# A change to a kernel

A Trainium2 kernel in raw Bass. Each change is traced through the code before it is run; then its result is given, and at the end why.

## The reference

~~~python
import numpy as np
import jax
import jax.numpy as jnp
def _softmax(x, axis=-1):
    return jax.nn.softmax(x, axis=axis)
def _gelu(x):
    return jax.nn.gelu(x, approximate=True)
def _silu(x):
    return jax.nn.silu(x)
def _sigmoid(x):
    return jax.nn.sigmoid(x)
def _layernorm(x, axis=-1, eps=1e-05):
    m = jnp.mean(x, axis=axis, keepdims=True)
    v = jnp.var(x, axis=axis, keepdims=True)
    return (x - m) / jnp.sqrt(v + eps)
def _scatter_add(tgt, idx, src, axis=0):
    return tgt.at[idx].add(src)
def _segment_sum(src, seg, n):
    return jax.ops.segment_sum(src, seg, n)
kernel_name = 'mk_rec_standalone_d1_rec_r8_12985b'
def setup_inputs(seed: int=0):
    np.random.seed(seed)
    _w = jnp.asarray
    def _rec_inputs():
        import jax
        import jax.numpy as jnp
        _rk = jax.random.key(seed)
        r_ids = jax.random.randint(jax.random.fold_in(_rk, 1), (512, 32, 20), 0, 12500, jnp.int32)
        r_lengths = jax.random.randint(jax.random.fold_in(_rk, 2), (512, 32), 0, 21, jnp.int32)
        return (r_ids, r_lengths)
    r_ids, r_lengths = _rec_inputs()
    def _L0_rec_setup():
        import jax, jax.numpy as jnp
        import numpy as np
        B, F, V, L, E = (512, 32, 12500, 20, 64)
        key = jax.random.key(seed)
        k1, k2, k3 = jax.random.split(key, 3)
        ids = jax.random.randint(k1, (B, F, L), 0, V, dtype=jnp.int64)
        lengths = jax.random.randint(k2, (B, F), 0, L + 1, dtype=jnp.int64)
        tables = jax.random.normal(k3, (F, V, E), dtype=jnp.float32) * 0.02
        return {'ids': ids, 'lengths': lengths, 'tables': tables}
    _L0_rec_all = _L0_rec_setup()
    _L0_rec_in = {k: v for k, v in _L0_rec_all.items() if k in ('tables',)}
    del _L0_rec_all
    return {'r_ids': r_ids, 'r_lengths': r_lengths, 'L0_rec_tables': _L0_rec_in['tables']}
def reference(r_ids, r_lengths, L0_rec_tables):
    import jax
    import jax.numpy as jnp
    def _L0_rec_ref(ids, lengths, tables):
        import jax, jax.numpy as jnp
        import numpy as np
        B, F, V, L, E = (512, 32, 12500, 20, 64)
        F_, V_, E_ = tables.shape
        Bq, _, L_ = ids.shape
        flat = tables.reshape(F_ * V_, E_)
        offs = jnp.arange(F_, dtype=ids.dtype)[None, :, None] * V_
        emb = flat[ids + offs]
        mask = (jnp.arange(L_) < lengths[..., None]).astype(emb.dtype)
        pooled = jnp.einsum('bfle,bfl->bfe', emb, mask)
        out = pooled.reshape(Bq, F_ * E_)
        return jnp.nan_to_num(out)
    y = _L0_rec_ref(r_ids, r_lengths, L0_rec_tables)
    return y
_drawn_inputs = setup_inputs
def setup_inputs(seed=0):
    import zlib
    import numpy as np
    out = dict(_drawn_inputs(seed))
    spreads = {}
    factors = {}
    for name, (base, spread) in spreads.items():
        noise = np.random.default_rng([zlib.crc32(name.encode()), seed]).standard_normal(out[name].shape)
        drawn = base * np.exp(spread * noise) if base else spread * noise
        out[name] = jnp.asarray(drawn.astype(out[name].dtype))
    for name, factor in factors.items():
        out[name] = (out[name] * factor).astype(out[name].dtype)
    return out
~~~

## The kernel

This version passes the check below.

~~~python
from contextlib import ExitStack
import concourse.bass as bass
from concourse import mybir
P = 128
SLOTS = 4
SKIP = 1 << 22
FMAX = 3.4028234663852886e38
ALU = mybir.AluOpType
F32 = mybir.dt.float32
I32 = mybir.dt.int32
AX_X = mybir.AxisListType.X
def build_embedding_bag(nc, ids, lengths, tables, out):
    B, F, L = ids.shape
    _, V, E = tables.shape
    BLOCKS = B // P
    TILES = BLOCKS * F
    STEPS = TILES // SLOTS
    assert B % P == 0 and F % SLOTS == 0 and F * V + SKIP < 1 << 24
    table_rows = tables.rearrange("f v e -> (f v) e")
    ids_rows = ids.rearrange("(k p) f l -> p k (f l)", p=P)
    length_rows = lengths.rearrange("(k p) f -> p k f", p=P)
    out_rows = out.rearrange("(k p) n -> k p n", p=P)
    with ExitStack() as ctx:
        def sb(name, shape, dt):
            return ctx.enter_context(nc.sbuf_tensor(name, shape, dt))
        def sem(name):
            return ctx.enter_context(nc.semaphore(name))
        id_tile = sb("id_tile", [P, BLOCKS, F * L], I32)
        len_tile = sb("len_tile", [P, BLOCKS, F], I32)
        first_row = sb("first_row", [P, F, L], I32)
        position = sb("position", [P, F, L], I32)
        masked = sb("masked", [P, F, L], I32)
        row_of = sb("row_of", [P, TILES, L], I32)
        row_now = sb("row_now", [P, SLOTS, L], I32)
        rows = sb("rows", [P, SLOTS, L * E], F32)
        pooled = sb("pooled", [P, BLOCKS, F * E], F32)
        clamped = sb("clamped", [P, F * E], F32)
        is_number = sb("is_number", [P, F * E], I32)
        result = sb("result", [P, BLOCKS, F * E], F32)
        ids_in = sem("ids_in")
        lengths_in = sem("lengths_in")
        iotas_done = sem("iotas_done")
        index_step = sem("index_step")
        buffer_ready = [sem(f"buffer_ready{s}") for s in range(SLOTS)]
        rows_in = [sem(f"rows_in{s}") for s in range(SLOTS)]
        fill_begun = sem("fill_begun")
        pooled_done = sem("pooled_done")
        clean_step = sem("clean_step")
        block_done = sem("block_done")
        stored = sem("stored")
        block = ctx.enter_context(nc.Block())
        @block.sync
        def _(sp):
            sp.dma_start(id_tile[:], ids_rows).then_inc(ids_in, 16)
            sp.dma_start(len_tile[:], length_rows).then_inc(lengths_in, 16)
            for k in range(BLOCKS):
                sp.wait_ge(block_done, k + 1)
                sp.dma_start(out_rows[k], result[:, k, :]).then_inc(stored, 16)
            sp.wait_ge(stored, 16 * BLOCKS)
        @block.gpsimd
        def _(pool):
            nc.gpsimd.iota(first_row[:], pattern=[[V, F], [0, L]], base=0, channel_multiplier=0).then_inc(iotas_done, 1)
            nc.gpsimd.iota(position[:], pattern=[[0, F], [1, L]], base=0, channel_multiplier=0).then_inc(iotas_done, 1)
            last_row = pool.to_reg(F * V - 1)
            with pool.Fori(0, STEPS) as step:
                for s in range(SLOTS):
                    pool.wait_ge(buffer_ready[s], step + 1)
                    pool.sem_inc(fill_begun, 1)
                    for l in range(L):
                        nc.gpsimd.indirect_dma_start(
                            out=rows[:, s, l * E:(l + 1) * E], out_offset=None, in_=table_rows,
                            in_offset=bass.IndirectOffsetOnAxis(ap=row_now[:, s, l:l + 1], axis=0),
                            bounds_check=last_row, oob_is_err=False).then_inc(rows_in[s], 16)
        @block.vector
        def _(dve):
            dve.wait_ge(iotas_done, 2)
            dve.wait_ge(ids_in, 16)
            dve.wait_ge(lengths_in, 16)
            n = 0
            for k in range(BLOCKS):
                idx = row_of[:, k * F:(k + 1) * F, :]
                lens = len_tile[:, k, :].unsqueeze(2).to_broadcast([P, F, L])
                nc.vector.tensor_tensor(masked[:], position[:], lens, ALU.is_ge).then_inc(index_step, 1)
                nc.vector.tensor_tensor(idx, id_tile[:, k, :].rearrange("p (f l) -> p f l", l=L), first_row[:],
                                        ALU.add).then_inc(index_step, 1)
                n += 2
                dve.wait_ge(index_step, n)
                nc.vector.scalar_tensor_tensor(out=idx, in0=masked[:], scalar=float(SKIP), in1=idx,
                                               op0=ALU.mult, op1=ALU.add).then_inc(index_step, 1)
                n += 1
                dve.wait_ge(index_step, n)
            for s in range(SLOTS):
                nc.vector.memset(rows[:, s, :], 0.0).then_inc(index_step, 1)
                n += 1
                dve.wait_ge(index_step, n)
                nc.vector.tensor_copy(row_now[:, s, :], row_of[:, s, :]).then_inc(buffer_ready[s], 1)
            def pool_tile(step, s):
                t = step * SLOTS + s
                dve.wait_ge(rows_in[s], (step + 1) * 16 * L)
                nc.vector.tensor_reduce(
                    out=pooled[:].rearrange("p k (f e) -> p (k f) e", e=E)[:, bass.ds(t, 1), :].rearrange("p a e -> p (a e)"),
                    in_=rows[:, s, :].rearrange("p (l e) -> p e l", e=E), axis=AX_X, op=ALU.add).then_inc(pooled_done, 1)
                dve.wait_ge(pooled_done, t + 1)
            with dve.Fori(0, STEPS - 1) as step:
                for s in range(SLOTS):
                    pool_tile(step, s)
                    nc.vector.memset(rows[:, s, :], 0.0).then_inc(index_step, 1)
                    dve.wait_ge(index_step, step * SLOTS + (n + s + 1))
                    nc.vector.tensor_copy(row_now[:, s, :],
                                          row_of[:, bass.ds((step + 1) * SLOTS + s, 1), :].rearrange("p a l -> p (a l)")
                                          ).then_inc(buffer_ready[s], 1)
            for s in range(SLOTS):
                pool_tile(STEPS - 1, s)
            c = 0
            for k in range(BLOCKS):
                nc.vector.memset(result[:, k, :], 0.0).then_inc(clean_step, 1)
                nc.vector.tensor_scalar(clamped[:], pooled[:, k, :], FMAX, -FMAX, ALU.min, ALU.max).then_inc(clean_step, 1)
                nc.vector.tensor_tensor(is_number[:], pooled[:, k, :], pooled[:, k, :], ALU.is_equal).then_inc(clean_step, 1)
                c += 3
                dve.wait_ge(clean_step, c)
                nc.vector.copy_predicated(result[:, k, :], is_number[:], clamped[:]).then_inc(block_done, 1)
                dve.wait_ge(block_done, k + 1)
_INS = ["r_ids", "r_lengths", "L0_rec_tables"]
def kernel(**inputs):
    import numpy as _np
    import concourse.bacc as _bacc
    from concourse import mybir as _mybir
    from concourse.bass_utils import run_bass_kernel_spmd as _run
    nc = _bacc.Bacc("TRN2", target_bir_lowering=False, num_devices=1)
    arrays, args = {}, []
    for name in _INS:
        a = _np.ascontiguousarray(inputs[name])
        arrays[f"in_{name}_dram"] = a
        args.append(nc.dram_tensor(f"in_{name}_dram", a.shape, _mybir.dt.from_np(a.dtype), kind="ExternalInput").ap())
    B, F, _ = inputs["r_ids"].shape
    E = inputs["L0_rec_tables"].shape[2]
    out = nc.dram_tensor("out_0_dram", (B, F * E), _mybir.dt.float32, kind="ExternalOutput").ap()
    build_embedding_bag(nc, *args, out)
    r = _run(nc, [arrays], core_ids=[0])
    return r.results[0]["out_0_dram"]
~~~

## The check

Each version is built for the chip and then run in the instruction-level simulator with its race detector on. The run must end, and the outputs must be finite and agree with the reference within bounds. A version can fail by a data race, a semaphore race, a deadlock, NaN or inf, wrong values, a read of memory that it has not written, or a refusal by the build. The simulator fills memory that was never written with NaN and refuses most reads of bytes that still belong to an earlier tile.

## Change 1, to the kernel above

~~~diff
--- before.py
+++ after.py
@@ -2,139 +2,438 @@
 import concourse.bass as bass
 from concourse import mybir
 P = 128
-SLOTS = 4
+M = 20
+ROUNDS = 4
+TRIO = 3
+GROUP = 2 * TRIO
+SETS = 3
+CHUNKS = 7
+PER_CHUNK = 6
+SLOTS = 3
+CLEAN = 256
+LAG = 2
 SKIP = 1 << 22
 FMAX = 3.4028234663852886e38
+MAGIC = 12582912.0
 ALU = mybir.AluOpType
+ACT = mybir.ActivationFunctionType
 F32 = mybir.dt.float32
+F16 = mybir.dt.float16
+BF16 = mybir.dt.bfloat16
 I32 = mybir.dt.int32
 AX_X = mybir.AxisListType.X
-def build_embedding_bag(nc, ids, lengths, tables, out):
+def geometry(B, V):
+    J = -(-V // P)
+    HALF = B // 2
+    return J, HALF, 1 + CHUNKS * PER_CHUNK
+def build_embedding_bag(nc, ids, lengths, tables, lookup_ids, lookup_lengths, lookup_place, ramps, fold, out):
     B, F, L = ids.shape
     _, V, E = tables.shape
+    J, HALF, GROUPS = geometry(B, V)
+    G = F - M
     BLOCKS = B // P
-    TILES = BLOCKS * F
-    STEPS = TILES // SLOTS
-    assert B % P == 0 and F % SLOTS == 0 and F * V + SKIP < 1 << 24
+    FPR = M // ROUNDS
+    PHASES = 2 * FPR
+    WIDE = J * TRIO
+    JC = J // CHUNKS
+    CE = JC * E
+    PADDED = GROUPS * GROUP
+    PIECES = G * E // CLEAN
+    assert BLOCKS == ROUNDS and M % ROUNDS == 0 and J % CHUNKS == 0 and JC % 2 == 0 and G % SLOTS == 0
+    assert PADDED >= HALF and TRIO * L <= 64 and WIDE <= 512 and HALF <= 256 and 2 * E == P
+    assert (M - 1) * V + J * P <= F * V and F * V + SKIP < 1 << 24
     table_rows = tables.rearrange("f v e -> (f v) e")
-    ids_rows = ids.rearrange("(k p) f l -> p k (f l)", p=P)
-    length_rows = lengths.rearrange("(k p) f -> p k f", p=P)
     out_rows = out.rearrange("(k p) n -> k p n", p=P)
+    half_rows = out.rearrange("(h k p) n -> h p k n", h=2, p=P)
     with ExitStack() as ctx:
         def sb(name, shape, dt):
             return ctx.enter_context(nc.sbuf_tensor(name, shape, dt))
+        def psum(name, shape, dt):
+            return ctx.enter_context(nc.psum_tensor(name, shape, dt))
         def sem(name):
             return ctx.enter_context(nc.semaphore(name))
-        id_tile = sb("id_tile", [P, BLOCKS, F * L], I32)
-        len_tile = sb("len_tile", [P, BLOCKS, F], I32)
-        first_row = sb("first_row", [P, F, L], I32)
-        position = sb("position", [P, F, L], I32)
-        masked = sb("masked", [P, F, L], I32)
-        row_of = sb("row_of", [P, TILES, L], I32)
+        counts = [sb(f"counts{h}", [P, J, PADDED], BF16) for h in range(2)]
+        table = sb("table", [P, 2, J * E], F32)
+        low = sb("low", [P, J * E], BF16)
+        onehot_p = sb("onehot_p", [P, SETS, P], BF16)
+        onehot_j = sb("onehot_j", [P, SETS, WIDE], BF16)
+        ramp = sb("ramp", [P, P + WIDE], F16)
+        place = sb("place", [P, 2], F32)
+        p_of = sb("p_of", [P, M * 2 * GROUPS], F32)
+        j_of = sb("j_of", [P, M * 2 * GROUPS], F32)
+        folder = sb("folder", [P, E], F32)
+        sums_sb = sb("sums_sb", [P, 2, HALF], F32)
+        clean = sb("clean", [P, 2, 2 * E], F32)
+        row_of = sb("row_of", [P, BLOCKS * G + SLOTS, L], I32)
         row_now = sb("row_now", [P, SLOTS, L], I32)
         rows = sb("rows", [P, SLOTS, L * E], F32)
-        pooled = sb("pooled", [P, BLOCKS, F * E], F32)
-        clamped = sb("clamped", [P, F * E], F32)
-        is_number = sb("is_number", [P, F * E], I32)
-        result = sb("result", [P, BLOCKS, F * E], F32)
-        ids_in = sem("ids_in")
-        lengths_in = sem("lengths_in")
+        gathered = sb("gathered", [P, G * E], F32)
+        gathered_clean = sb("gathered_clean", [P, G * E], F32)
+        zero = sb("zero", [P, CLEAN], F32)
+        is_nan = sb("is_nan", [P, CLEAN], I32)
+        N = M * 2 * GROUPS
+        scratch = counts[1][:].rearrange("p a b -> p (a b)").bitcast(I32)
+        at = [0]
+        def piece(n, dt=I32):
+            at[0] += n
+            v = scratch[:, at[0] - n:at[0]]
+            return v if dt == I32 else v.bitcast(dt)
+        look_id, look_len = piece(N), piece(N)
+        work_a, work_b = piece(N, F32), piece(N, F32)
+        id_tile = piece(BLOCKS * G * L).rearrange("p (k n) -> p k n", k=BLOCKS)
+        len_tile = piece(BLOCKS * G).rearrange("p (k n) -> p k n", k=BLOCKS)
+        first_row = piece(G * L).rearrange("p (f l) -> p f l", l=L)
+        position = piece(G * L).rearrange("p (f l) -> p f l", l=L)
+        masked = piece(G * L).rearrange("p (f l) -> p f l", l=L)
+        pairs = [psum(f"pairs{s}", [P, 2, 512], F32) for s in range(SETS)]
+        sums = psum("sums", [P, 2, 256], F32)
+        folded = psum("folded", [P, 2, 256], F32)
+        inputs_in = sem("inputs_in")
+        lookups_in = sem("lookups_in")
+        gather_in = sem("gather_in")
         iotas_done = sem("iotas_done")
-        index_step = sem("index_step")
+        table_in = [sem(f"table_in{c}") for c in range(CHUNKS)]
+        table_landed = sem("table_landed")
+        onehots_ready = [sem(f"onehots_ready{s}") for s in range(SETS)]
+        counted = [sem(f"counted{s}") for s in range(SETS)]
+        set_free = [sem(f"set_free{s}") for s in range(SETS)]
+        rest_done = sem("rest_done")
+        parts_ready = sem("parts_ready")
+        table_used = sem("table_used")
+        sums_done = sem("sums_done")
+        sums_saved = sem("sums_saved")
+        folded_done = sem("folded_done")
+        cleaned = sem("cleaned")
+        stored = [sem(f"stored{h}") for h in range(2)]
+        vec = sem("vec")
+        clean_step = sem("clean_step")
+        buffer_zeroed = sem("buffer_zeroed")
         buffer_ready = [sem(f"buffer_ready{s}") for s in range(SLOTS)]
+        fill_begun = sem("fill_begun")
         rows_in = [sem(f"rows_in{s}") for s in range(SLOTS)]
-        fill_begun = sem("fill_begun")
-        pooled_done = sem("pooled_done")
-        clean_step = sem("clean_step")
-        block_done = sem("block_done")
-        stored = sem("stored")
+        added = sem("added")
+        gathered_ready = sem("gathered_ready")
+        gathered_stored = sem("gathered_stored")
+        def set_of(ph, g):
+            return (ph + g) % SETS
+        def uses(rnd, ph, c, i, s):
+            per_round = sum(set_of(a, g) == s for a in range(PHASES) for g in range(GROUPS))
+            before = sum(set_of(a, g) == s for a in range(ph) for g in range(GROUPS))
+            inside = sum(set_of(ph, g) == s for g in range(1 + i))
+            return rnd * per_round + c * (PER_CHUNK // SETS) + (before + inside)
         block = ctx.enter_context(nc.Block())
         @block.sync
         def _(sp):
-            sp.dma_start(id_tile[:], ids_rows).then_inc(ids_in, 16)
-            sp.dma_start(len_tile[:], length_rows).then_inc(lengths_in, 16)
-            for k in range(BLOCKS):
-                sp.wait_ge(block_done, k + 1)
-                sp.dma_start(out_rows[k], result[:, k, :]).then_inc(stored, 16)
-            sp.wait_ge(stored, 16 * BLOCKS)
+            sp.dma_start(look_id, lookup_ids).then_inc(lookups_in, 16)
+            sp.dma_start(look_len, lookup_lengths).then_inc(lookups_in, 16)
+            sp.dma_start(ramp[:], ramps).then_inc(inputs_in, 16)
+            sp.dma_start(place[:], lookup_place).then_inc(inputs_in, 16)
+            sp.dma_start(folder[:], fold).then_inc(inputs_in, 16)
+            def load(f, c, wait=True):
+                if wait and c == CHUNKS - 1:
+                    sp.wait_ge(sums_done, 2 * f)
+                elif wait:
+                    sp.wait_ge(table_used, (f - 1) * (CHUNKS - 1) + (c + 1))
+                src = table_rows[bass.ds(f * V, J * P), :].rearrange("(p j) e -> p (j e)", j=J)
+                sp.dma_start(table[:, 0, c * CE:(c + 1) * CE], src[:, c * CE:(c + 1) * CE]).then_inc(table_in[c], 16)
+            def report(f, c):
+                sp.wait_ge(table_in[c], f * 16 + 16)
+                sp.sem_inc(table_landed, 1)
+            def store(f, h):
+                sp.wait_ge(cleaned, 2 * f + (h + 1))
+                dst = half_rows[h][:, :, bass.ds(f * E, E)]
+                sp.dma_start(dst, clean[:, h, :].rearrange("p (k e) -> p k e", e=E)).then_inc(stored[h], 16)
+            for c in range(CHUNKS):
+                load(0, c, wait=False)
+            for c in range(CHUNKS):
+                report(0, c)
+            with sp.Fori(1, M) as f:
+                for c in range(CHUNKS):
+                    load(f, c)
+                    if c:
+                        report(f, c - 1)
+                report(f, CHUNKS - 1)
+                store(f - 1, 0)
+                store(f - 1, 1)
+            store(M - 1, 0)
+            store(M - 1, 1)
+            for h in range(2):
+                sp.wait_ge(stored[h], 16 * M)
         @block.gpsimd
         def _(pool):
-            nc.gpsimd.iota(first_row[:], pattern=[[V, F], [0, L]], base=0, channel_multiplier=0).then_inc(iotas_done, 1)
-            nc.gpsimd.iota(position[:], pattern=[[0, F], [1, L]], base=0, channel_multiplier=0).then_inc(iotas_done, 1)
+            nc.gpsimd.iota(first_row, pattern=[[V, G], [0, L]], base=M * V, channel_multiplier=0).then_inc(iotas_done, 1)
+            nc.gpsimd.iota(position, pattern=[[0, G], [1, L]], base=0, channel_multiplier=0).then_inc(iotas_done, 1)
             last_row = pool.to_reg(F * V - 1)
-            with pool.Fori(0, STEPS) as step:
-                for s in range(SLOTS):
-                    pool.wait_ge(buffer_ready[s], step + 1)
+            with pool.Fori(0, ROUNDS) as rnd:
+                for t in range(G):
+                    s = t % SLOTS
+                    pool.wait_ge(buffer_ready[s], rnd * (G // SLOTS) + (t // SLOTS + 1))
                     pool.sem_inc(fill_begun, 1)
                     for l in range(L):
                         nc.gpsimd.indirect_dma_start(
                             out=rows[:, s, l * E:(l + 1) * E], out_offset=None, in_=table_rows,
                             in_offset=bass.IndirectOffsetOnAxis(ap=row_now[:, s, l:l + 1], axis=0),
                             bounds_check=last_row, oob_is_err=False).then_inc(rows_in[s], 16)
+        @block.scalar
+        def _(act):
+            ids_rows = ids[:, M:F, :].rearrange("(k p) f l -> p k (f l)", p=P)
+            len_rows = lengths[:, M:F].rearrange("(k p) f -> p k f", p=P)
+            act.dma_start(id_tile, ids_rows).then_inc(gather_in, 16)
+            act.dma_start(len_tile, len_rows).then_inc(gather_in, 16)
+            def save_counts(rnd, ph, c, i):
+                s = set_of(ph, i + 1)
+                g = PER_CHUNK * c + (i + 1)
+                act.wait_ge(counted[s], uses(rnd, ph, c, i, s) + 1)
+                dst = counts[ph % 2][:, :, bass.ds(g * GROUP, GROUP)].rearrange("p j (t b) -> p t j b", t=2)
+                src = pairs[s][:, :, 0:WIDE].rearrange("p t (j b) -> p t j b", b=TRIO)
+                nc.scalar.activation(dst, src, ACT.Copy).then_inc(set_free[s], 1)
+            def save_sums(q, h):
+                act.wait_ge(sums_done, q + 1)
+                nc.scalar.activation(sums_sb[:, h, :], sums[:, h, 0:HALF], ACT.Copy).then_inc(sums_saved, 1)
+            def store_gathered(rnd):
+                act.wait_ge(gathered_ready, rnd * PIECES + PIECES)
+                dst = out_rows[bass.ds(rnd, 1), :, M * E:F * E].rearrange("a p n -> (a p) n")
+                act.dma_start(dst, gathered_clean[:]).then_inc(gathered_stored, 16)
+            def round_(rnd, first):
+                for ph in range(PHASES):
+                    q = rnd * PHASES + ph
+                    save_counts(rnd, ph, 0, -1)
+                    if ph == 1 and not first:
+                        store_gathered(rnd - 1)
+                    with act.Fori(0, CHUNKS) as c:
+                        for i in range(PER_CHUNK - 1):
+                            save_counts(rnd, ph, c, i)
+                    if not (first and ph == 0):
+                        save_sums(q - 1, (ph - 1) % 2)
+            round_(0, True)
+            with act.Fori(1, ROUNDS) as rnd:
+                round_(rnd, False)
+            save_sums(2 * M - 1, 1)
+            store_gathered(ROUNDS - 1)
+            act.wait_ge(gathered_stored, 16 * ROUNDS)
+        @block.tensor
+        def _(pe):
+            pe.wait_ge(inputs_in, 48)
+            def count(rnd, ph, c, i):
+                s = set_of(ph, i + 1)
+                n = uses(rnd, ph, c, i, s)
+                pe.wait_ge(onehots_ready[s], n + 1)
+                if not (isinstance(n, int) and n == 0):
+                    pe.wait_ge(set_free[s], n)
+                for t in range(2):
+                    last = nc.tensor.matmul(pairs[s][:, t, 0:WIDE], onehot_p[64 * t:64 * t + 64, s, :],
+                                            onehot_j[64 * t:64 * t + 64, s, :], start=True, stop=True)
+                last.then_inc(counted[s], 1)
+            parts = table[:].bitcast(BF16).rearrange("p t (j e x) -> p t j e x", e=E, x=2)
+            def multiply(h, j0, j1, used):
+                for j in range(j0, j1):
+                    for x, part in enumerate((parts[:, 0, j, :, 1], parts[:, 1, j, :, 1],
+                                              low[:, j * E:(j + 1) * E])):
+                        n = 3 * j + x
+                        r = 64 * (n % 2)
+                        last = nc.tensor.matmul(sums[r:r + E, h, 0:HALF], part, counts[h][:, j, 0:HALF],
+                                                start=(n < 2), stop=(n >= 3 * J - 2))
+                if j1 == J:
+                    last.then_inc(sums_done, 1)
+                elif used:
+                    last.then_inc(table_used, 1)
+            def fold_sums(q, h):
+                pe.wait_ge(sums_saved, q + 1)
+                if not (isinstance(q, int) and q < 2):
+                    pe.wait_ge(cleaned, q - 1)
+                for k in range(HALF // P):
+                    last = nc.tensor.matmul(folded[:, h, k * E:(k + 1) * E], sums_sb[:, h, k * P:(k + 1) * P],
+                                            folder[:], start=True, stop=True)
+                last.then_inc(folded_done, 1)
+            def phase(rnd, ph, with_counts=True, with_products=True, with_fold=True):
+                q = rnd * PHASES + ph
+                h = (ph - 1) % 2
+                if with_counts:
+                    count(rnd, ph, 0, -1)
+                if with_products:
+                    for s in range(SETS):
+                        pe.wait_ge(set_free[s], uses(rnd, ph, 0, -2, s))
+                    if not (isinstance(q, int) and q < 3):
+                        pe.wait_ge(sums_saved, q - 2)
+                for c in range(CHUNKS):
+                    for i in range(PER_CHUNK):
+                        if with_counts:
+                            count(rnd, ph, c, i)
+                        if with_products and i % 3 == 2:
+                            if h == 0 and i == 2:
+                                pe.wait_ge(parts_ready, rnd * (FPR * CHUNKS) + ((ph - 1) // 2 * CHUNKS + c + 1))
+                            half = JC // 2
+                            j0 = c * JC + (i // 3) * half
+                            multiply(h, j0, j0 + half, used=(h == 1 and i == 5))
+                    if c == 0 and with_fold:
+                        fold_sums(q - 2, ph % 2)
+            for ph in range(PHASES):
+                phase(0, ph, with_products=ph >= 1, with_fold=ph >= 2)
+            with pe.Fori(1, ROUNDS) as rnd:
+                for ph in range(PHASES):
+                    phase(rnd, ph)
+            phase(ROUNDS, 0, with_counts=False)
+            fold_sums(2 * M - 1, 1)
         @block.vector
         def _(dve):
+            n = [0]
+            def step(ins):
+                n[0] += 1
+                ins.then_inc(vec, 1)
+                dve.wait_ge(vec, n[0])
+            nc.vector.memset(zero[:], 0.0)
+            nc.vector.memset(row_of[:, BLOCKS * G:, :], 0)
+            for s in range(SLOTS):
+                nc.vector.memset(rows[:, s, :], 0.0)
             dve.wait_ge(iotas_done, 2)
-            dve.wait_ge(ids_in, 16)
-            dve.wait_ge(lengths_in, 16)
-            n = 0
+            dve.wait_ge(gather_in, 32)
             for k in range(BLOCKS):
-                idx = row_of[:, k * F:(k + 1) * F, :]
-                lens = len_tile[:, k, :].unsqueeze(2).to_broadcast([P, F, L])
-                nc.vector.tensor_tensor(masked[:], position[:], lens, ALU.is_ge).then_inc(index_step, 1)
-                nc.vector.tensor_tensor(idx, id_tile[:, k, :].rearrange("p (f l) -> p f l", l=L), first_row[:],
-                                        ALU.add).then_inc(index_step, 1)
-                n += 2
-                dve.wait_ge(index_step, n)
-                nc.vector.scalar_tensor_tensor(out=idx, in0=masked[:], scalar=float(SKIP), in1=idx,
-                                               op0=ALU.mult, op1=ALU.add).then_inc(index_step, 1)
-                n += 1
-                dve.wait_ge(index_step, n)
-            for s in range(SLOTS):
-                nc.vector.memset(rows[:, s, :], 0.0).then_inc(index_step, 1)
-                n += 1
-                dve.wait_ge(index_step, n)
-                nc.vector.tensor_copy(row_now[:, s, :], row_of[:, s, :]).then_inc(buffer_ready[s], 1)
-            def pool_tile(step, s):
-                t = step * SLOTS + s
-                dve.wait_ge(rows_in[s], (step + 1) * 16 * L)
-                nc.vector.tensor_reduce(
-                    out=pooled[:].rearrange("p k (f e) -> p (k f) e", e=E)[:, bass.ds(t, 1), :].rearrange("p a e -> p (a e)"),
-                    in_=rows[:, s, :].rearrange("p (l e) -> p e l", e=E), axis=AX_X, op=ALU.add).then_inc(pooled_done, 1)
-                dve.wait_ge(pooled_done, t + 1)
-            with dve.Fori(0, STEPS - 1) as step:
-                for s in range(SLOTS):
-                    pool_tile(step, s)
-                    nc.vector.memset(rows[:, s, :], 0.0).then_inc(index_step, 1)
-                    dve.wait_ge(index_step, step * SLOTS + (n + s + 1))
-                    nc.vector.tensor_copy(row_now[:, s, :],
-                                          row_of[:, bass.ds((step + 1) * SLOTS + s, 1), :].rearrange("p a l -> p (a l)")
-                                          ).then_inc(buffer_ready[s], 1)
-            for s in range(SLOTS):
-                pool_tile(STEPS - 1, s)
-            c = 0
-            for k in range(BLOCKS):
-                nc.vector.memset(result[:, k, :], 0.0).then_inc(clean_step, 1)
-                nc.vector.tensor_scalar(clamped[:], pooled[:, k, :], FMAX, -FMAX, ALU.min, ALU.max).then_inc(clean_step, 1)
-                nc.vector.tensor_tensor(is_number[:], pooled[:, k, :], pooled[:, k, :], ALU.is_equal).then_inc(clean_step, 1)
-                c += 3
-                dve.wait_ge(clean_step, c)
-                nc.vector.copy_predicated(result[:, k, :], is_number[:], clamped[:]).then_inc(block_done, 1)
-                dve.wait_ge(block_done, k + 1)
-_INS = ["r_ids", "r_lengths", "L0_rec_tables"]
-def kernel(**inputs):
-    import numpy as _np
-    import concourse.bacc as _bacc
-    from concourse import mybir as _mybir
-    from concourse.bass_utils import run_bass_kernel_spmd as _run
-    nc = _bacc.Bacc("TRN2", target_bir_lowering=False, num_devices=1)
-    arrays, args = {}, []
-    for name in _INS:
-        a = _np.ascontiguousarray(inputs[name])
-        arrays[f"in_{name}_dram"] = a
-        args.append(nc.dram_tensor(f"in_{name}_dram", a.shape, _mybir.dt.from_np(a.dtype), kind="ExternalInput").ap())
-    B, F, _ = inputs["r_ids"].shape
-    E = inputs["L0_rec_tables"].shape[2]
-    out = nc.dram_tensor("out_0_dram", (B, F * E), _mybir.dt.float32, kind="ExternalOutput").ap()
+                idx = row_of[:, k * G:(k + 1) * G, :]
+                lens = len_tile[:, k, :].unsqueeze(2).to_broadcast([P, G, L])
+                nc.vector.tensor_tensor(masked, position, lens, ALU.is_ge)
+                step(nc.vector.tensor_tensor(idx, id_tile[:, k, :].rearrange("p (f l) -> p f l", l=L), first_row, ALU.add))
+                step(nc.vector.scalar_tensor_tensor(out=idx, in0=masked, scalar=float(SKIP), in1=idx,
+                                                    op0=ALU.mult, op1=ALU.add))
+                if k == 0:
+                    for s in range(SLOTS):
+                        nc.vector.tensor_copy(row_now[:, s, :], row_of[:, s, :]).then_inc(buffer_ready[s], 1)
+            dve.wait_ge(inputs_in, 48)
+            dve.wait_ge(lookups_in, 32)
+            step(nc.vector.tensor_scalar(work_a, look_id, 1.0 / J, 0.5 / J - 0.5, ALU.mult, ALU.add))
+            step(nc.vector.tensor_scalar(p_of[:], work_a, MAGIC, MAGIC, ALU.add, ALU.subtract))
+            step(nc.vector.scalar_tensor_tensor(out=work_b, in0=p_of[:], scalar=-float(J), in1=look_id,
+                                                op0=ALU.mult, op1=ALU.add))
+            step(nc.vector.tensor_scalar(work_a, work_b, float(TRIO), place[:, 1:2], ALU.mult, ALU.add))
+            step(nc.vector.scalar_tensor_tensor(out=j_of[:], in0=look_len, scalar=place[:, 0:1], in1=work_a,
+                                                op0=ALU.is_gt, op1=ALU.mult))
+            def onehots(rnd, ph, c, i):
+                s = set_of(ph, i + 1)
+                k = uses(rnd, ph, c, i, s)
+                if not (isinstance(k, int) and k == 0):
+                    dve.wait_ge(counted[s], k)
+                col = rnd * (PHASES * GROUPS) + c * PER_CHUNK + (ph * GROUPS + i + 1)
+                nc.vector.tensor_scalar(onehot_p[:, s, :], ramp[:, 0:P], p_of[:, bass.ds(col, 1)], None, ALU.is_equal)
+                nc.vector.tensor_scalar(onehot_j[:, s, :], ramp[:, P:], j_of[:, bass.ds(col, 1)], None,
+                                        ALU.is_equal).then_inc(onehots_ready[s], 1)
+            def save_counts(rnd, ph, c, i):
+                s = set_of(ph, i + 1)
+                g = PER_CHUNK * c + (i + 1)
+                dve.wait_ge(counted[s], uses(rnd, ph, c, i, s) + 1)
+                dst = counts[ph % 2][:, :, bass.ds(g * GROUP, GROUP)].rearrange("p j (t b) -> p t j b", t=2)
+                src = pairs[s][:, :, 0:WIDE].rearrange("p t (j b) -> p t j b", b=TRIO)
+                nc.vector.tensor_copy(dst, src).then_inc(set_free[s], 1)
+            high_of_table = table[:, 0, :].bitcast(BF16).rearrange("p (n x) -> p n x", x=2)[:, :, 1]
+            high_of_rest = table[:, 1, :].bitcast(BF16).rearrange("p (n x) -> p n x", x=2)[:, :, 1]
+            def cut_rest(f, c):
+                sl = bass.ds(c * CE, CE)
+                dve.wait_ge(table_landed, f * CHUNKS + c + 1)
+                nc.vector.tensor_tensor(table[:, 1, sl], table[:, 0, sl], high_of_table[:, sl],
+                                        ALU.subtract).then_inc(rest_done, 1)
+            def cut_low(f, c):
+                sl = bass.ds(c * CE, CE)
+                dve.wait_ge(rest_done, f * CHUNKS + c + 1)
+                nc.vector.tensor_tensor(low[:, sl], table[:, 1, sl], high_of_rest[:, sl],
+                                        ALU.subtract).then_inc(parts_ready, 1)
+            def cleaning(dst, src, k):
+                w = dst.shape[1]
+                nc.vector.tensor_scalar(dst, src, FMAX, -FMAX, ALU.min, ALU.max).then_inc(clean_step, 1)
+                nc.vector.tensor_tensor(is_nan[:, 0:w], src, src, ALU.not_equal).then_inc(clean_step, 1)
+                dve.wait_ge(clean_step, k * 2 + 2)
+                return nc.vector.copy_predicated(dst, is_nan[:, 0:w], zero[:, 0:w])
+            def clean_half(rnd, ph):
+                q = rnd * PHASES + (ph - 2)
+                h = ph % 2
+                dve.wait_ge(folded_done, q + 1)
+                f = rnd * FPR + (ph // 2 - 1)
+                if not (isinstance(f, int) and f == 0):
+                    dve.wait_ge(stored[h], f * 16)
+                cleaning(clean[:, h, :], folded[:, h, 0:2 * E], q + rnd * PIECES).then_inc(cleaned, 1)
+                dve.wait_ge(cleaned, q + 1)
+            def clean_gathered(rnd):
+                if not (isinstance(rnd, int) and rnd == 0):
+                    dve.wait_ge(gathered_stored, rnd * 16)
+                for m in range(PIECES):
+                    sl = slice(m * CLEAN, (m + 1) * CLEAN)
+                    cleaning(gathered_clean[:, sl], gathered[:, sl],
+                             rnd * (PHASES + PIECES) + (PHASES - 2 + m)).then_inc(gathered_ready, 1)
+                    dve.wait_ge(gathered_ready, rnd * PIECES + (m + 1))
+            def add_rows(rnd, t):
+                s = t % SLOTS
+                k = rnd * G + t
+                dve.wait_ge(rows_in[s], rnd * (G // SLOTS * 16 * L) + (t // SLOTS + 1) * 16 * L)
+                nc.vector.tensor_reduce(out=gathered[:, t * E:(t + 1) * E],
+                                        in_=rows[:, s, :].rearrange("p (l e) -> p e l", e=E),
+                                        axis=AX_X, op=ALU.add).then_inc(added, 1)
+                dve.wait_ge(added, k + 1)
+                nc.vector.memset(rows[:, s, :], 0.0).then_inc(buffer_zeroed, 1)
+                dve.wait_ge(buffer_zeroed, k + 1)
+                nc.vector.tensor_copy(row_now[:, s, :], row_of[:, bass.ds(k + SLOTS, 1), :].rearrange("p a l -> p (a l)")
+                                      ).then_inc(buffer_ready[s], 1)
+            def chunk(rnd, ph, c, cut):
+                f = rnd * FPR + ph // 2
+                for i in range(PER_CHUNK):
+                    onehots(rnd, ph, c, i)
+                    if cut is not None and i == 0:
+                        cut_rest(f, c + cut)
+                    if cut is not None and i == 3:
+                        cut_low(f, c + cut)
+                save_counts(rnd, ph, c, PER_CHUNK - 1)
+            def round_(rnd, first):
+                t = 0
+                for ph in range(PHASES):
+                    onehots(rnd, ph, 0, -1)
+                    for lo, hi in ((0, LAG), (LAG, CHUNKS)):
+                        cut = {(0, LAG): -LAG, (1, 0): CHUNKS - LAG}.get((ph % 2, lo))
+                        if first and ph == 0 and lo == 0:
+                            for c in range(lo, hi):
+                                chunk(rnd, ph, c, cut)
+                        else:
+                            with dve.Fori(lo, hi) as c:
+                                chunk(rnd, ph, c, cut)
+                        while t < G and t * 2 * PHASES // G <= 2 * ph + (lo > 0):
+                            add_rows(rnd, t)
+                            t += 1
+                        if lo == 0 and not (first and ph < 2):
+                            clean_half(rnd, ph)
+                clean_gathered(rnd)
+            round_(0, True)
+            with dve.Fori(1, ROUNDS) as rnd:
+                round_(rnd, False)
+            clean_half(ROUNDS, 0)
+            clean_half(ROUNDS, 1)
+def kernel(r_ids, r_lengths, L0_rec_tables):
+    import numpy as np
+    import concourse.bacc as bacc
+    from concourse.bass_utils import run_bass_kernel_spmd
+    ids, lengths, tables = (np.ascontiguousarray(a) for a in (r_ids, r_lengths, L0_rec_tables))
+    B, F, L = ids.shape
+    _, V, E = tables.shape
+    J, HALF, GROUPS = geometry(B, V)
+    def by_group(a):
+        padded = np.zeros((2, GROUPS * GROUP, M, L), a.dtype)
+        padded[:, :HALF] = a.reshape(2, HALF, M, L)
+        there = np.zeros((2, 64, M, 2, GROUPS), a.dtype)
+        there[:, :TRIO * L] = padded.reshape(2, GROUPS, 2, TRIO, M, L).transpose(2, 3, 5, 4, 0, 1).reshape(
+            2, TRIO * L, M, 2, GROUPS)
+        return there.reshape(P, M * 2 * GROUPS)
+    place = np.zeros((2, 64, 2), np.float32)
+    place[:, :, 0] = 1 << 20
+    place[:, :TRIO * L, 0] = np.arange(TRIO * L) % L
+    place[:, :TRIO * L, 1] = 1 + np.arange(TRIO * L) // L
+    ramps = np.concatenate([np.arange(P), 1 + np.arange(J * TRIO)]).astype(np.float16)
+    arrays = {
+        "ids": ids,
+        "lengths": lengths,
+        "tables": tables,
+        "lookup_ids": by_group(ids[:, :M]),
+        "lookup_lengths": by_group(np.broadcast_to(lengths[:, :M, None], (B, M, L))),
+        "lookup_place": place.reshape(P, 2),
+        "ramps": np.tile(ramps, (P, 1)),
+        "fold": np.tile(np.eye(E, dtype=np.float32), (2, 1)),
+    }
+    nc = bacc.Bacc("TRN2", target_bir_lowering=False, num_devices=1)
+    args = [nc.dram_tensor(n, a.shape, mybir.dt.from_np(a.dtype), kind="ExternalInput").ap()
+            for n, a in arrays.items()]
+    out = nc.dram_tensor("out", (B, F * E), F32, kind="ExternalOutput").ap()
     build_embedding_bag(nc, *args, out)
-    r = _run(nc, [arrays], core_ids=[0])
-    return r.results[0]["out_0_dram"]
+    return run_bass_kernel_spmd(nc, [arrays], core_ids=[0]).results[0]["out"]
~~~

### Trace

1. Hunks in order.
 - Constants and geometry: J=98, HALF=256, GROUPS=43, G=12, FPR=5, PHASES=10, WIDE=294, JC=14, CE=896, PADDED=258, PIECES=3.
 - SBUF: new `counts`, `table`, `low`, one-hots, `clean` and `gathered`, with prep scratch aliased onto `counts[1]`.
 - PSUM: `pairs0..2`, `sums`, `folded`.
 - Semaphores: the old set becomes 43.
 - SP: loads seven table chunks per feature and stores halves.
 - Pool: gathers only features 20..31, in 3 slots.
 - ACT and PE: two new streams.
 - DVE: one-hots, splitting, saves, cleaning.
 - `kernel`: host layouts of ids, lengths and ramps.

2. SBUF bytes per partition.
 - counts 101136, table 50176, low 12544, one-hots 768+1764, ramp 844, place 8, p_of and j_of 13760, folder 256.
 - sums_sb 2048, clean 1024, row_of 4080, row_now 240, rows 15360, gathered pair 6144, zero and is_nan 2048.
 - The total is 212200, or about 212352 with 32-byte rounding. The Trainium skill (SBUF) leaves about 208 KiB = 212992, so it fits by roughly 640 bytes.
 - PSUM: 3×2 banks + 1 + 1 = 8, exactly full.

3. Does scratch fit and die in time? It takes 4·1720+960+48+720 = 8608 words of 12642. `counts[1]` is first written in phase 1, behind `onehots_ready` from DVE instructions that follow the waited write of `j_of`. Closed.

4. Lookup arithmetic. `1.0 / J, 0.5 / J - 0.5` followed by adding and subtracting MAGIC rounds to floor(id/98) with no ties. `work_b` is id mod 98, and `j_of` is 3j+1+b when length > l, else 0. `ramp[:, P:]` holds 1..294, so column 3j+b matches. Rows 60..63 of each half have place 2^20 and give 0. The column index `rnd*430 + c*6 + ph*43 + i + 1` equals q·43+g. Correct.

5. Set rotation. `uses` for group g=6c+i+1 counts groups 0..6c+i of the same set, two per chunk. First trip: n=0, so no wait. Group 3 of a phase waits for `set_free` from group 0. The last group, 42 (c=6, i=5), is saved by DVE. One-hot reuse waits for `counted[s]` ≥ k. No overwrite.

6. Table reuse. `load(f, c)` waits for `table_used` ≥ 6(f-1)+c+1, raised in the h=1 pass at i=5. Chunk 6 waits for `sums_done` ≥ 2f. `cut_rest` waits for `table_landed`, so rewriting `table[:, 1]` and `low` also follows the PE reads. Could this hang? In phase 2f, DVE at chunk 6 wants chunk 4 landed. SP reports it after load 5, which needs PE through chunk 5, whose one-hots and DVE save are already issued. No cycle. The last load reaches row 19·12500+12544, inside 400000.

7. Counts reuse. Saves of phase Q wait for a `counted` that PE raises after all products of phase Q-1. Products of phase Q wait for `set_free` at `uses(rnd, ph, 0, -2, s)`, which is every earlier save. Ordered.

8. Gather path. Slots are t%3; `rows_in` needs 320 per fill, 1280 per round. `buffer_ready` starts at 1 and the refill reads `row_of` at k+3, up to tile 50 of 51, with the spare rows zeroed. `clean_gathered` follows all twelve adds, since t=11 gives 18 ≤ 19. `gathered_stored` has one DMA in flight. `clean_step` indices: round 0 has eight halves then 8..10, round 1 starts at 11, the tail at 50. They agree.

9. Operands of `cleaning`. For `clean_half`, `src` is `folded[:, h, 0:2 * E]` in PSUM, and `tensor_tensor(is_nan[:, 0:w], src, src, ALU.not_equal)` takes two PSUM tensors. The Trainium skill (PSUM) says the second is then read as zeros with no error, which would mark each nonzero sum as NaN and zero it. Whether the build or simulator enforces or models this is not shown. It stays an open suspicion of wrong values on the chip.

10. Bank of `sums`. `[P, 2, 256]` fp32 is 2 KiB, so both halves share one bank. ACT reads half (Q-2)%2 while PE could start product Q-1 in the other half. The PE wait is `pe.wait_ge(sums_saved, q - 2)`, covering products 0..q-3 only, so product q-2 may still be in the read. Is there another order? In a middle phase, say Q=12, PE issues counts for groups 0..3 before the first `multiply` at i=2. Group 3 needs the save of group 0, which ACT issues after `save_sums(10)`. ACT is strict FIFO by the Trainium skill, so that read is finished. Middle phases are closed.

11. The last trip, `phase(ROUNDS, 0, with_counts=False)`: q=40, h=1, and no `count` is issued.
 - PE waits for `set_free` through phase 39. ACT's last contribution is save c=6, i=4, which comes before `save_sums(38, 0)`.
 - It then waits for `sums_saved` ≥ 38, meaning products 0..37.
 - h=1 has no `parts_ready` wait.
 - PE raised `sums_done` to 39 at the end of phase 39, and it goes straight to matmuls into `sums[r:r + E, 1, ...]`.
 - That same 39 releases ACT's `activation(sums_sb[:, 0, :], sums[:, 0, 0:HALF], ...)` on all 128 partitions.
 - Both touch one bank and shared quadrants with no order between them.
 The Trainium skill (PSUM) says a TensorE write with a ScalarE read there collides even at disjoint columns. The bytes are disjoint, so a purely byte-level detector would miss it.

12. Same question for `folded`, also one bank. `fold_sums(39, 1)` waits for `cleaned` ≥ 38 (q 0..37), yet DVE may be cleaning 38 from half 0. In normal phases the next one-hots order it; in the tail nothing does, though chunks 1..6 of products normally lie between. A second possible conflict.

13. Accumulation bits. n=0 starts quadrants 0-1 and n=1 starts quadrants 2-3; the other half's group is already complete, so clearing its bits loses no data. The two starts in `fold_sums` write disjoint columns and accumulate nothing. The two count matmuls, from different row tiles, go to separate banks. Closed.

14. Weighing. The arithmetic, reuse and counters hold in the steady state. The fault met on the printed lines is the tail of `sums`: PE and ACT on one bank, released by the same event. The `folded` tail follows. The double PSUM operand comes much earlier in the run, but its effect in the check is not shown. The forecast is a PSUM bank conflict, with substantial room for a pass if conflicts are judged by bytes.

Verdict before the run: it fails with a data race (chance of passing: 46 in 100).

### Result

The version was refused by the build.

~~~text
AssertionError: tensor_tensor: in0 and in1 cannot both be in PSUM; an instruction reads at most one non-scalar input from PSUM (copy one to SBUF first)
  line 399, in _: round_(0, True)
  line 397, in round_: clean_half(rnd, ph)
  line 350, in clean_half: cleaning(clean[:, h, :], folded[:, h, 0:2 * E], q + rnd * PIECES).then_inc(cleaned, 1)
  line 340, in cleaning: nc.vector.tensor_tensor(is_nan[:, 0:w], src, src, ALU.not_equal).then_inc(clean_step, 1)
~~~

## Trying a fix

Step 9 found this: the refused `tensor_tensor` in `cleaning` takes `src` twice, and `clean_half` passes `folded`, which lies in PSUM. The repair must supply an SBUF copy, completed before either read. Staging it in `clean_half` serves the only PSUM caller; `clean_gathered` already passes SBUF.

~~~diff
--- before.py
+++ after.py
@@ -108,4 +108,5 @@
         vec = sem("vec")
         clean_step = sem("clean_step")
+        staged = sem("staged")
         buffer_zeroed = sem("buffer_zeroed")
         buffer_ready = [sem(f"buffer_ready{s}") for s in range(SLOTS)]
@@ -348,5 +349,8 @@
                 if not (isinstance(f, int) and f == 0):
                     dve.wait_ge(stored[h], f * 16)
-                cleaning(clean[:, h, :], folded[:, h, 0:2 * E], q + rnd * PIECES).then_inc(cleaned, 1)
+                raw = is_nan[:, CLEAN - 2 * E:CLEAN].bitcast(F32)
+                nc.vector.tensor_copy(raw, folded[:, h, 0:2 * E]).then_inc(staged, 1)
+                dve.wait_ge(staged, q + 1)
+                cleaning(clean[:, h, :], raw, q + rnd * PIECES).then_inc(cleaned, 1)
                 dve.wait_ge(cleaned, q + 1)
             def clean_gathered(rnd):
~~~

Both comparison inputs now come from the unused upper 128 words of `is_nan`, so SBUF use is unchanged. `staged` counts one copy per half, matching `q + 1`, and `clean_step` keeps its numbering. Later full-width masks follow the `clean_step` and `cleaned` waits. The build may next meet an unseen refusal, and the tail bank conflicts in steps 11 and 12 remain if the simulator judges by bank. A pass is somewhat more likely than not. Chance of passing: 66 in 100.

The patched version failed with a data race.

~~~text
PsumBankConflict: PSUM bank conflict (core 0): Activation READ(sums) and the earlier PE WRITE(sums) both use PSUM bank 6, partitions 0-31, and nothing orders them: the earlier instruction is PE instruction #15005 and engine Activation is only synchronized with PE instructions through #14982. Two engines may not access one 2048-byte PSUM bank within the same 32-partition quadrant at the same time, reads included and whether or not their bytes overlap (here partitions 0-63 on PE and 0-127 on Activation): the bank is one single-ported RAM per partition and the hardware does not arbitrate. On trn2 the NEFF runs to completion and NRT reports TRAINIUM_NC_ERROR_TYPE_PSUM_COLLISION (NRT_EXEC_COMPLETED_WITH_ERR, code 1004), a colliding read can return corrupted data and a colliding Activation or DVE write is mostly dropped; measured for every pairing of a PE write, an Activation read or write and a DVE read or write in one block, clean across quadrants and across banks. Order the two with a semaphore wait, or put them on different banks. (neuron-cc's scheduler fences such pairs, in a pass con
~~~

### A second try, on top of the first

The first fault is gone; the refusal had hidden this one, which step 11 describes. Through phase 39, PE issues 3440 count, 11466 product and 76 fold matmuls, 14982 in all, the message's last synchronized number. PE #15005 is the tail's 23rd product matmul, `n` = 22, so `r` = 0 and partitions 0-63. `sums_done` = 39 frees ACT's `save_sums(38, 0)`, while `pe.wait_ge(sums_saved, q - 2)` asks only 38 in `phase(ROUNDS, 0, with_counts=False)`. Earlier phases get the missing order from their counts. The tail therefore needs `sums_saved` at 39, a wait for that read alone. Step 12's slip is the same: `fold_sums(2 * M - 1, 1)` waits for `cleaned` at 38 and must wait for 39, after DVE's read of half 0.

~~~diff
--- before.py
+++ after.py
@@ -257,4 +257,6 @@
                     if not (isinstance(q, int) and q < 3):
                         pe.wait_ge(sums_saved, q - 2)
+                    if not with_counts:
+                        pe.wait_ge(sums_saved, q - 1)
                 for c in range(CHUNKS):
                     for i in range(PER_CHUNK):
@@ -275,4 +277,5 @@
                     phase(rnd, ph)
             phase(ROUNDS, 0, with_counts=False)
+            pe.wait_ge(cleaned, 2 * M - 1)
             fold_sums(2 * M - 1, 1)
         @block.vector
~~~

ACT saves product 38 after `sums_done` reaches 39, before the tail, so the new wait for 39 can be met. The fold of product 38 lets DVE raise `cleaned` to 39 without any later PE work, so that wait also closes no cycle. Both `sums` and `folded` then have ordered bank accesses at the end. All steady phases before the tail were already simulated without an error. The remaining risk is the final stores, an unseen tail pair or wrong values. Chance of passing: 86 in 100.

The patched version passed the check.

The run confirms that both faults reported by the check are gone; the patched version was not run on a chip. The patch cures them. The wait on `cleaned` follows from the code, but no run tested it alone. It asks slightly more than the bank needs, since `staged` at 39 already covers DVE's last read of half 0. The tail gives up the overlap with both reads. The first try's "unused upper 128 words" are unused only by `clean_half`; `clean_gathered` fills all 256.

## Why change 1 failed

The deciding rule stands in the build's message and in the PSUM page of the Trainium skill: a VectorE instruction takes at most one tensor input from PSUM, and naming the same bytes twice does not exempt it. The kernel before the change had no PSUM tensor, so its self-comparison of `pooled` was legal.

The second rule is that two engines may not access one PSUM bank in the same quadrant without an order between them, even at disjoint columns. Waits on bytes alone do not give that order when both halves of `sums` share a bank. In the steady phases the count matmuls supplied it by way of `set_free`; the tail issues none.

The trace in hindsight. Step 9 quoted the exact line and the exact rule, then left it as "an open suspicion of wrong values" because enforcement "is not shown". Step 14 ranked it below a possible tail conflict, although the operand breach holds on every schedule and is met when the instruction is built. `folded = psum(...)` and `src, src` were enough to establish the fault; that the build refuses it is shown by the message.

Step 11 was right: once the refusal was mended, the run stopped in the tail on the `sums` conflict that it describes, so the forecast data race was real but hidden. Step 12's `folded` conflict follows from the printed waits, but no run reached it unpatched. Step 14's room for a pass "if conflicts are judged by bytes" closed too, since the check judges by bank and quadrant. The byte total of 212200 and the semaphore count of 43 recount correctly.

To carry over. When a VectorE instruction takes two tensor inputs, check the memory of both at every call, also where a helper passes one `src` twice. A certain breach of an operand rule, met when the instruction is built, ranks above a conflict that shows only in the run. Where a loop's tail drops work, check which orders that work supplied.
